# A change to a kernel

A Trainium2 kernel in raw Bass. Each change is traced through the code before it is run; then its result is given, and at the end why.

## The inputs

The reference program's inputs, by name, type and shape:

~~~text
x: float32 [16, 224, 512]
ctx_1024: float32 [16, 750, 512]
L0_xattn_Wq: float32 [512, 512]
L0_xattn_bq: float32 [512]
L0_xattn_Wk: float32 [512, 512]
L0_xattn_bk: float32 [512]
L0_xattn_Wv: float32 [512, 512]
L0_xattn_bv: float32 [512]
L0_xattn_Wo: float32 [512, 512]
L0_xattn_bo: float32 [512]
L0_ffn_w_gate: float32 [1408, 512]
L0_ffn_w_up: float32 [1408, 512]
L0_ffn_w_down: float32 [512, 1408]
~~~

## The kernel

This version passes the check below. Parts that the changes do not touch are left out, as marked.

~~~python
import concourse.bass as bass
from concourse import mybir
from contextlib import ExitStack
F32 = mybir.dt.float32
F32R = mybir.dt.float32r
U32 = mybir.dt.uint32
ALU = mybir.AluOpType
ACT = mybir.ActivationFunctionType
AX = mybir.AxisListType
P = 128
D = 512
KC = D // P
DK = 32
HG = P // DK
NG = D // P
SQ = 224
QH = SQ // 2
SK = 750
KT = 6
KW = SK // KT
SKP = (KT - 1) * KW + P + 1
KSPLIT = (0, 376, SK)
SHIFT = 3 * DK
MT = HG * SQ // P
STK = SHIFT + MT
F = 1408
FC = F // P
CH = (0, 512, 1024, F)
BLK = 16
RAWS = 3
OPERANDS = 6 * KC * D + 2 * KC * SKP + 2 * KC * SQ
EARLY = 2 * 2 * KC * P
GATE_UP = [(n, i) for lo in (0, 4, 8) for n in (0, 1) for i in range(lo, min(lo + 4, FC))]
EPS = 1e-5
PASSES = ((0, 0), (0, 1), (1, 0))
EXP_MASK = 0x7F800000
TIE_DOWN = 1.0 - 2.0 ** -22
ROUND = 1.5 * 2.0 ** 22
QSTEPS = 9
def reached(engine, sem, count):
    if not isinstance(count, int) or count > 0:
        engine.wait_ge(sem, count)
FFN_SLOTS = (0, 1, 3)
PROJECTIONS = ("k", "q", "v", "xt", "out", "turn", "first_turn")
PLACES = (
    {
# ... lines 47 to 50 left out
        "heads": 3.47,
        "heads_hi": 6.91,
        "sum_lo": 8.05,
        "k": (3.01, 5.26),
        "k_lo": (5.47, 7.13),
        "q": 7.96,
        "q_lo": 8.16,
        "v": (1.16, 9.3, 9.64),
        "out": (0.05, 10.75),
        "ctx": (0.05, 6.03, 6.92, 11.12),
        "xt": (0.05, 0.05),
        "xt_lo": (0.1, 5.76),
        "norm": (0.05, 1.32),
# ... lines 64 to 69 left out
    {
# ... lines 71 to 74 left out
        "heads": 5.32,
        "heads_hi": 5.86,
        "sum_lo": 11.9,
        "k": (0.05, 3.03),
        "k_lo": (1.34, 4.97),
        "q": 8.06,
        "q_lo": 8.5,
        "v": (6.67, 8.6, 10.24),
        "out": (0.38, 5.68),
        "ctx": (0.07, 0.07, 0.99, 5.0),
        "xt": (0.05, 0.98),
        "xt_lo": (4.3, 11.83),
        "norm": (1.37, 7.04),
# ... lines 88 to 93 left out
    {
# ... lines 95 to 98 left out
        "heads": 9.13,
        "heads_hi": 8.52,
        "sum_lo": 11.82,
        "k": (5.16, 7.43),
        "k_lo": (5.53, 9.19),
        "q": 8.7,
        "q_lo": 11.71,
        "v": (3.76, 7.05, 10.45),
        "out": (11.12, 11.66),
        "ctx": (0.05, 0.53, 0.64, 0.65),
        "xt": (1.48, 4.23),
        "xt_lo": (1.77, 4.6),
        "norm": (6.27, 11.9),
# ... lines 112 to 117 left out
    {
# ... lines 119 to 122 left out
        "heads": 0.61,
        "heads_hi": 6.62,
        "sum_lo": 9.74,
        "k": (1.19, 6.66),
        "k_lo": (1.54, 7.33),
        "q": 4.22,
        "q_lo": 4.26,
        "v": (2.18, 10.07, 11.51),
        "out": (0.55, 2.42),
        "ctx": (0.61, 0.61, 1.07, 3.43),
        "xt": (5.01, 5.81),
        "xt_lo": (11.02, 11.9),
        "norm": (0.05, 2.44),
# ... lines 136 to 142 left out
def attend_units(g):
    at = PLACES[g % NG]
    return [(place, (kind, g, p)) for kind, places in (("pv", "pv"),) for p, place in enumerate(at[places])]
def slot_units(g, first, last):
    at = PLACES[g]
    placed = [(float(i), ("score", g, i // 4, i % 4)) for i in range(12)]
    def add(where, *units):
        places = where if isinstance(where, tuple) else (where,)
        placed.extend(zip(places, units))
# ... lines 152 to 191 left out
        add(at["add_bias"], ("add_bias", 0))
    if g < 2 or not last:
        add(at["k"], ("k", g + 2, 0), ("k", g + 2, 1))
        add(at["k_lo"], ("k_lo", g + 2, 0), ("k_lo", g + 2, 1))
        add(at["q"], ("q", g + 2))
        add(at["q_lo"], ("q_lo", g + 2))
        add((at["q"] + 0.3, at["q"] + 1.0, at["q"] + 1.7, at["q"] + 2.4), *[("mask_q", g + 2, j) for j in range(HG)])
        ahead, half = g // 2, 1 - g // 2
        add(at["v"], *[("v", ahead, half, 3 * (g % 2) + n) for n in range(3)])
    return [unit for _, unit in sorted(placed, key=lambda item: item[0])]
def last_units():
    placed = [(0, 5.0, ("first_load", 0)), (0, 5.0, ("first_load", 1))]
    placed += [(2, 0.45, ("turn_load", j)) for j in range(RAWS)]
    for j in range(len(GATE_UP) - 1):
        g, at = (2, 1.2 + 1.08 * j) if j < 10 else (3, 0.2 + 1.08 * (j - 10))
# ... lines 207 to 216 left out
    return [[(at, unit) for slot, at, unit in placed if slot == g] for g in range(NG)]
def batch_units(first, last):
    return [u for g in range(NG) for u in slot_units(g, first, last)]
def start_units():
# ... lines 221 to 232 left out
LAST_UNITS = last_units()
END_UNITS = [unit for place, unit in sorted(attend_units(NG - 1), key=lambda item: item[0]) if place >= 12]
END_UNITS += [("turn", 21), ("turn_hi", 21), ("ffn_store", 2), ("first_turn", 1), ("inverse", 3, 0), ("inverse", 3, 1), ("heads", 3), ("heads_hi", 3), ("sum_lo", 3), ("first_turn_hi", 1), ("turn_lo", 21), ("first_turn_lo", 1), ("out", 0, 0), ("out", 0, 1)]
END_UNITS += [("store_x1", 0, 0), ("store_x1", 0, 1)]
def attention(nc, ctx, dram, ident, ln_consts, x1, ffn_raw, ffn_quant, batches, region, ctx_raw, early, gate_up, xqt, fs):
    def sb(name, shape, dt=F32):
        return ctx.enter_context(nc.sbuf_tensor(name, shape, dt))
    def bank(name):
        return ctx.enter_context(nc.psum_tensor(name, [P, 512], F32))
    def sem(name):
        return ctx.enter_context(nc.semaphore(name))
    taken = [0, 0]
    def take(whole, rows, cols):
        n = 0 if whole is region else 1
        at = taken[n]
        taken[n] += rows * cols
        flat = whole[:, at:at + rows * cols]
        return flat if rows == 1 else flat.rearrange("p (r c) -> p r c", r=rows)
    w_hi_lo = [[take(region, KC, D) for h in range(2)] for n in range(3)]
    w_hi_lo.append([sb(f"wo_{h}", [P, KC, D], F32R) for h in ("hi", "lo")])
    W_K, W_Q, W_V, W_O = range(4)
# ... lines 254 to 339 left out
    turned = sem("weight_turned")
    turn_hi = sem("weight_hi_done")
    turn_lo = sem("weight_lo_done")
    STACK_DMAS = 5 * HG
    def index_of(unit, b):
        kind = unit[0]
        if kind == "v":
            return ((b + unit[1]) * 2 + unit[2]) * KT + unit[3]
        per = {"score": 12, "max": 2 * MT, "shift": 1, "k": 2, "q": 1, "pv": 3, "sum": 1}
        if kind in per:
            place = unit[2] * 4 + unit[3] if kind == "score" else unit[2] if len(unit) > 2 else 0
            return (b * NG + unit[1]) * per[kind] + place
        return (b + unit[1]) * {"xt": 2, "out": 2, "ctx": KC}[kind] + unit[2]
    def count(b, *unit):
        return index_of(unit, b) + 1
    def stack_count(b, t):
        return (b * (NG // 2) + t // 2 + 1) * 16 * STACK_DMAS
    def low_count(b, t):
        return (b * NG + t + 1) * 16 * HG
    def freed(engine, unit, b):
        kind = unit[0]
        if kind == "turn":
            engine.wait_ge(turn_lo, unit[1] + 1)
            return
        if kind == "first_turn":
            engine.wait_ge(fs["x_lo"], unit[1] + 1)
            return
        done = {"k": lo_done["k"], "q": lo_done["q"], "xt": lo_done["xt"], "v": v_copied, "out": x1_done,
                "max": max_reduced, "shift": shift_copied}[kind]
        reached(engine, done, count(b, *unit))
    def phases(engine, body):
        body(0, start_units(), [None, None], [None] * 3)
        v_end = [("v", 0, 0, KT - 2), ("v", 0, 0, KT - 1)]
        m_end = [("max", 0, 2 * MT - 2), ("max", 0, 2 * MT - 1), ("shift", 0, 0)]
        body(0, batch_units(True, False), list(v_end), list(m_end))
        for b in range(1, batches - 1):
            body(b, batch_units(False, False), list(v_end), list(m_end))
        body(batches - 1, batch_units(False, True), list(v_end), list(m_end))
        w_last = [u for u in batch_units(False, True) if u[0] in PROJECTIONS][-2:]
        body(batches - 1, END_UNITS, w_last, [None] * 3)
# ... lines 380 to 601 left out
    def _(dve):
        def body(b, units, proj_last, max_last):
            proj = mx = 0
            where = {}
            for u in units:
# ... lines 607 to 704 left out
                elif kind == "first_norm2":
                    dve.wait_ge(fs["pow_steps"], 2 * t + 2)
                    nc.vector.tensor_scalar(xn_whole[:, t, :], xn_whole[:, t, :], first_mean_var[:, t, 0:1],
                                            first_rstd[:, t:t + 1], ALU.subtract, ALU.mult).then_inc(fs["x_normed"], 1)
                elif kind == "first_quant":
                    if u[2] > 1:
                        dve.wait_ge(fs["q_steps"], QSTEPS * t + u[2] - 1)
                    else:
                        dve.wait_ge(fs["x_normed"], t + 1)
                        dve.wait_ge(made["pv"], count(b, "pv", 1, 2))
                    if t == 1 and u[2] == 4:
                        dve.wait_ge(fs["x_turned"], 1)
                    quantize_step(nc, u[2], xn_whole[:, t, :], first_scaled, first_scaled, (first_power, first_round),
                                  first_scales).then_inc(fs["q_steps"], 1)
                elif kind == "first_turn_lo":
                    dve.wait_ge(fs["x_hi"], t + 1)
                    nc.vector.tensor_tensor(xqt[t][1], where[("first_turn", t)][:, :].rearrange("p (c k) -> p c k", c=KC),
                                            xqt[t][0].bitcast(F32), ALU.subtract).then_inc(fs["x_lo"], 1)
                elif kind == "norm2":
                    n = 2 * (b + t) + u[2]
                    dve.wait_ge(pow_steps, 2 * n + 2)
                    nc.vector.tensor_scalar(xn[:, u[2], :], xn[:, u[2], :], mean_var[:, u[2], 0:1],
                                            rstd[:, u[2]:u[2] + 1], ALU.subtract, ALU.mult).then_inc(xn_done, 1)
                elif kind == "out":
                    dve.wait_ge(made["out"], count(b, *u))
# ... lines 730 to 732 left out
                elif kind == "split_w":
                    dve.wait_ge(w_hi_done, t + 1)
                    nc.vector.tensor_tensor(w_hi_lo[t][1][:, :, :], w_raw[t],
                                            w_hi_lo[t][0][:, :, :].bitcast(F32), ALU.subtract).then_inc(w_lo_done, 1)
        for q in q_masked:
            nc.vector.memset(q[:, :, :].bitcast(F32), 0.0).then_inc(masks_zeroed, 1)
        nc.vector.memset(neg_max[:, :], 0.0).then_inc(neg_zeroed, 1)
        nc.vector.memset(ones[:, :], 1.0).then_inc(consts_made, 1)
        nc.vector.memset(ln_consts[:, 0:1], -0.5).then_inc(consts_made, 1)
        nc.vector.memset(ln_consts[:, 1:2], EPS).then_inc(consts_made, 1)
        dve.wait_ge(small_loaded, 64)
        dve.wait_ge(neg_zeroed, 1)
# ... lines 745 to 747 left out
    def _(pool):
        def body(b, units, proj_last, max_last):
            for u in units:
                kind, t = u[0], u[1]
                if kind == "norm":
                    n = 2 * (b + t) + u[2]
                    pool.wait_ge(var_done, n + 1)
                    nc.gpsimd.tensor_tensor(rstd[:, u[2]:u[2] + 1], mean_var[:, u[2], 1:2], ln_consts[0:QH, 1:2],
                                            ALU.add).then_inc(pow_steps, 1)
                    pool.wait_ge(pow_steps, 2 * n + 1)
                    nc.gpsimd.tensor_tensor(rstd[:, u[2]:u[2] + 1], rstd[:, u[2]:u[2] + 1], ln_consts[0:QH, 0:1],
                                            ALU.pow).then_inc(pow_steps, 1)
                elif kind == "first_norm":
                    pool.wait_ge(fs["ln_steps"], 2 * t + 2)
                    nc.gpsimd.tensor_tensor(first_rstd[:, t:t + 1], first_mean_var[:, t, 1:2], ln_consts[:, 1:2],
                                            ALU.add).then_inc(fs["pow_steps"], 1)
                    pool.wait_ge(fs["pow_steps"], 2 * t + 1)
                    nc.gpsimd.tensor_tensor(first_rstd[:, t:t + 1], first_rstd[:, t:t + 1], ln_consts[:, 0:1],
                                            ALU.pow).then_inc(fs["pow_steps"], 1)
                elif kind == "add_bias":
                    reached(pool, res_loaded, 16 * (b + t + 1))
                    for h in range(2):
                        nc.gpsimd.tensor_tensor(res[:, h, :], res[:, h, :], bo_rows[:, :], ALU.add)\
                            .then_inc(bias_added, 1)
        nc.gpsimd.memset(ident[:, :], 0.0).then_inc(ident_made, 1)
        for par in range(2):
            nc.gpsimd.memset(kstack[par][0:SHIFT, :, SK:SKP].bitcast(F32), 0.0).then_inc(pads_zeroed, 1)
        for part in ctx_part:
            nc.gpsimd.memset(part[:, :, SK:SKP].bitcast(F32), 0.0).then_inc(pads_zeroed, 1)
        pool.wait_ge(ident_made, 1)
        nc.gpsimd.affine_select(out=ident[:, :], in_=ident[:, :], compare_op=ALU.not_equal, fill=1.0,
# ... lines 779 to 783 left out
    def _(sp):
        def share_of(weights, m, b):
            return weights[m].rearrange("r c -> (r c)").rearrange("(p b k) -> b p k", p=P, k=share)[
                bass.ds(b, 1), :, :].rearrange("b p k -> (b p) k")
        heads_of = [slice(j * DK, (j + 1) * DK) for j in range(HG)]
        def rows(tensor, b, h=None):
            view = tensor.rearrange("b (h p) d -> b p h d", h=2)
            if h is None:
                return view[bass.ds(b, 1), :, :, :].rearrange("b p h d -> (b p) h d")
            return view[bass.ds(b, 1), :, h, :].rearrange("b p d -> (b p) d")
        def body(b, units, proj_last, max_last):
            for u in units:
# ... lines 796 to 810 left out
                elif kind == "ffn_store":
                    chain = 3 * b + t
                    sp.wait_ge(fw_steps, QSTEPS * (chain + 1))
                    sp.dma_start(share_of(ffn_quant, chain // batches, chain % batches), fw_share[chain % 2][:, :])\
                        .then_inc(fw_stored[chain % 2], 16)
                elif kind == "first_load":
                    sp.wait_ge(made["xt"], 2 * batches)
                    sp.wait_ge(x1_stored, 64)
                    sp.dma_start(xn_whole[:, t, :], x1.rearrange("b s d -> (b s) d").rearrange("(n p) d -> n p d", p=P)[
                        bass.ds(t, 1), :, :].rearrange("a p d -> (a p) d")).then_inc(fs["x_loaded"][t], 16)
                elif kind == "turn_load":
                    if t < 2:
                        sp.wait_ge(fw_stored[t], 16 * batches)
                    n, i = GATE_UP[t]
                    reached(sp, turned, t - RAWS + 1)
                    sp.dma_start(turn_raw[t % RAWS][:, :], ffn_quant[n].rearrange("(i p) k -> i p k", p=P)[
                        bass.ds(i, 1), :, :].rearrange("a p k -> (a p) k")).then_inc(turn_loaded[t % RAWS], 16)
                elif kind == "load_ctx":
                    reached(sp, lo_done["ctx"], KC * (b + t))
# ... lines 830 to 837 left out
                elif kind == "store_x1":
                    reached(sp, x1_done, count(b, "out", t, u[2]))
                    sp.dma_start(rows(x1, b + t, u[2]), res[:, u[2], :]).then_inc(x1_stored, 16)
                elif kind == "stack_low":
                    par = t % 2
# ... lines 843 to 858 left out
def quantize_step(nc, n, x, a, out, work, scales):
    width = x.shape[1]
    nb = width // BLK
    amax, scale, inv = (s[:, 0:nb] for s in scales)
    power, t = (w[:, 0:width] for w in work)
    def blocks(ap):
        return ap.rearrange("p (n k) -> p n k", k=BLK)
    def spread(ap):
        return ap.unsqueeze(2).to_broadcast([P, nb, BLK])
    dve = nc.vector
    if n == 1:
        return dve.tensor_reduce(amax, blocks(x), AX.X, ALU.max, apply_absolute_value=True)
    if n == 2:
        return dve.tensor_scalar(scale, amax, 1.0 / 6.0, 1e-12, ALU.mult, ALU.max)
    if n == 3:
        return dve.reciprocal(inv, scale)
    if n == 4:
        return dve.scalar_tensor_tensor(blocks(a), blocks(x), TIE_DOWN, spread(inv), ALU.mult, ALU.mult)
    if n == 5:
        return dve.tensor_scalar(power.bitcast(U32), a.bitcast(U32), EXP_MASK, None, ALU.bitwise_and)
    if n == 6:
        return dve.tensor_scalar(power, power, 1.0, None, ALU.max)
    if n == 7:
        return dve.scalar_tensor_tensor(t, power, ROUND, a, ALU.mult, ALU.add)
    if n == 8:
        return dve.scalar_tensor_tensor(t, power, -ROUND, t, ALU.mult, ALU.add)
    return dve.tensor_tensor(blocks(out), blocks(t), spread(scale), ALU.mult)
def period_units(n, first=None, left=None):
    def has(k):
        return (first is None or first + k >= 0) and (left is None or k < left)
    def quant(*steps):
        return [("quant", n, s, has(-1), has(2)) for s in steps if has(-1) or has(2)]
    def when(k, *units):
        return list(units) if has(k) else []
    return [*when(3, ("load", n + 3)), *when(0, ("gate_up", n, 0)), *quant(1, 2),
            *when(-3, ("store", n - 3)), *quant(3, 4), *when(-1, ("load_res", n - 1)),
            *when(1, ("turn_x", n + 1)), *when(-2, ("turn_h", n - 2, 0, has(1))),
            *when(3, ("norm", n + 3)), *when(0, ("hidden", n, 0), ("gate_up", n, 1)),
            *quant(5), *when(1, ("turn_x_lo", n + 1)), *quant(6), *when(-2, ("turn_h_lo", n - 2, 0)),
            *when(-2, ("turn_h", n - 2, 1, has(1)), ("down", n - 2, 0), ("turn_h", n - 2, 2, has(1))),
            *quant(7), *when(0, ("hidden", n, 1)), *when(-2, ("turn_h_lo", n - 2, 1)),
            *when(3, ("normalize", n + 3)), *when(0, ("gate_up", n, 2)), *quant(8),
            *when(-2, ("turn_h_lo", n - 2, 2)),  *when(0, ("hidden", n, 2)),
            *when(-2, ("down", n - 2, 1), ("down", n - 2, 2)), *quant(9)]
def ffn_start_units():
    return [("load", 2)] + [("down_load", i) for i in range(RAWS)] + [("norm", 2), ("normalize", 2)]
def with_down(units, turns):
    out = []
    left = list(turns)
    for u in units:
        out.append(u)
        if u[0] == "gate_up":
            now, left = left[:2], left[2:]
            for i in now:
                out += [("down_turn", i)] + ([("down_load", i + RAWS)] if i + RAWS < FC else [])
        if u[0] == "hidden":
            now = [i for i in turns if ("down_turn", i) in out and ("down_turn_lo", i) not in out]
            out += [("down_turn_lo", i) for i in now]
    return out + [("down_turn_lo", i) for i in turns if ("down_turn_lo", i) not in out]
def feed_forward(nc, ctx, x1, out, ffn, ident, ln_consts, tiles, ffn_quant, xqt, fs):
    def sb(name, shape, dt=F32):
        return ctx.enter_context(nc.sbuf_tensor(name, shape, dt))
    def bank(name):
        return ctx.enter_context(nc.psum_tensor(name, [P, 512], F32))
    def sem(name):
        return ctx.enter_context(nc.semaphore(name))
    W = F + D
    xn = [sb(f"f_xn{i}", [P, D]) for i in range(2)]
    hidden = sb("f_hidden", [P, W])
    scaled = sb("f_scaled", [P, W])
    work = [sb(f"f_{n}", [P, W]) for n in ("power", "round")]
    scales = [sb(f"f_{n}", [P, W // BLK]) for n in ("amax", "scale", "inv_scale")]
    quantized = sb("f_quantized", [P, W])
    hqt = [sb(f"f_hqt{h}", [P, FC, P], F32R) for h in range(2)]
    down_raw = [hqt[r // 2][:, (r % 2) * KC:(r % 2 + 1) * KC, :].bitcast(F32) for r in range(RAWS)]
    act_gate = [sb(f"f_act_gate{i}", [P, 512]) for i in range(2)]
    res = [sb(f"f_res{i}", [P, D]) for i in range(2)]
    stats = sb("f_stats", [P, 6])
    mean_var = sb("f_mean_var", [P, 2])
    rstd = sb("f_rstd", [P, 1])
# ... lines 939 to 941 left out
    turn_bank = [bank(f"turn_bank{i}") for i in range(2)]
# ... lines 943 to 949 left out
    q_steps = fs["q_steps"]
    x_turned = fs["x_turned"]
    x_hi = fs["x_hi"]
    x_lo = fs["x_lo"]
    down_loaded = [sem(f"f_down_loaded{r}") for r in range(RAWS)]
    down_turned = sem("f_down_turned")
    down_hi = sem("f_down_hi")
    down_lo = sem("f_down_lo")
    gated = sem("f_gate_up_made")
    silu_done = sem("f_silu_done")
    hidden_done = sem("f_hidden_done")
    h_turned = sem("f_h_turned")
    h_hi = sem("f_h_hi")
    h_lo = sem("f_h_lo")
    down_part = sem("f_down_part")
    y_done = sem("f_y_done")
    def phases(engine, body):
        body(0, ffn_start_units())
        body(0, with_down([u for u in period_units(0, first=0) if u[0] not in ("turn_x", "turn_x_lo")], range(6)))
        body(0, with_down(period_units(1, first=1), range(6, FC)))
        body(0, period_units(2, first=2))
        with engine.Fori(1, tiles // 2 - 2) as i:
            body(i, period_units(1) + period_units(2))
        for n in range(1, 6):
            body(tiles // 2 - 2, period_units(n, left=4 - n))
        body(tiles // 2 - 2, [("store", 3)])
    def quant_count(tile, step):
        return QSTEPS * tile + step
    def chunk(c):
        return slice(CH[c], CH[c + 1])
    def by_chunk(ap):
        return ap.rearrange("p (m k) -> p m k", k=P)
    block = ctx.enter_context(nc.Block())
    @block.sync
    def _(sp):
        batches = x1.shape[0]
        xs = x1.rearrange("b s d -> (b s) d").rearrange("(n p) d -> n p d", p=P)
        ys = out.rearrange("b s d -> (b s) d").rearrange("(n p) d -> n p d", p=P)
        def body(i, units):
            for kind, n, *_rest in units:
                tile = 2 * i + n
                if kind == "load":
                    reached(sp, x_normed, tile - 1)
                    sp.dma_start(xn[n % 2][:, :], xs[bass.ds(tile, 1), :, :].rearrange("a p d -> (a p) d"))\
                        .then_inc(x_loaded[n % 2], 16)
                elif kind == "down_load":
                    if n == 0:
                        sp.wait_ge(fs["x1_stored"], 32 * batches)
                        for par in range(2):
                            sp.wait_ge(fs["fw_stored"][par], 16 * 3 * batches // 2)
                    reached(sp, down_turned, n - RAWS + 1)
                    sp.dma_start(down_raw[n % RAWS], ffn_quant[2].rearrange("(m p) (j k) -> j p m k", p=P, k=P)[
                        bass.ds(n, 1), :, :, :].rearrange("a p m k -> (a p) m k")).then_inc(down_loaded[n % RAWS], 16)
                elif kind == "load_res":
                    reached(sp, stored[n % 2], 16 * (i + n // 2))
                    sp.dma_start(res[n % 2][:, :], xs[bass.ds(tile, 1), :, :].rearrange("a p d -> (a p) d"))\
                        .then_inc(res_loaded[n % 2], 16)
                elif kind == "store":
                    reached(sp, y_done, tile + 1)
                    sp.dma_start(ys[bass.ds(tile, 1), :, :].rearrange("a p d -> (a p) d"), res[n % 2][:, :])\
                        .then_inc(stored[n % 2], 16)
        phases(sp, body)
        for par in range(2):
            sp.wait_ge(stored[par], 16 * (tiles // 2))
    @block.tensor
    def _(pe):
        def body(i, units):
            for kind, n, *rest in units:
                tile = 2 * i + n
                if kind == "turn_x":
                    reached(pe, q_steps, quant_count(tile, QSTEPS))
                    reached(pe, x_lo, tile)
                    reached(pe, h_lo, 3 * (tile - 4) + 2)
                    for c in range(KC):
                        col = F + c * P
                        last = nc.tensor.transpose(turn_bank[0][:, c * P:(c + 1) * P], quantized[:, col:col + P],
                                                   ident[:, :])
                    last.then_inc(x_turned, 1)
                elif kind == "down_turn":
                    pe.wait_ge(down_loaded[n % RAWS], 16 * (n // RAWS) + 16)
                    reached(pe, down_lo, n - 1)
                    for c in range(KC):
                        last = nc.tensor.transpose(down_bank[n % 2][:, c * P:(c + 1) * P], down_raw[n % RAWS][:, c, :],
                                                   ident[:, :])
                    last.then_inc(down_turned, 1)
                elif kind == "gate_up":
                    c = rest[0]
                    q = 3 * tile + c
                    par = (3 * n + c) % 2
                    w = CH[c + 1] - CH[c]
                    reached(pe, x_lo, tile + 1)
                    reached(pe, hidden_done, q - 1)
                    for m, banks in ((0, gate_bank), (1, up_bank)):
                        k = 0
                        for kc in range(KC):
                            for xs_, ws in PASSES:
                                last = nc.tensor.matmul(banks[par][:, 0:w], xqt[n % 2][xs_][:, kc, :],
                                                        ffn[m][ws][:, kc, chunk(c)], start=(k == 0), stop=(k == 11))
                                k += 1
                    last.then_inc(gated, 1)
                elif kind == "turn_h":
                    c, after_x = rest
                    q = 3 * tile + c
                    reached(pe, q_steps, quant_count(tile + 3, QSTEPS))
                    reached(pe, h_lo, q - 1 if c else q)
                    if c == 1 and after_x:
                        reached(pe, x_lo, tile + 4)
                    for m in range(CH[c] // P, CH[c + 1] // P):
                        col = m * P - CH[c]
                        last = nc.tensor.transpose(turn_bank[1 - c % 2][:, col:col + P],
                                                   quantized[:, m * P:(m + 1) * P], ident[:, :])
                    last.then_inc(h_turned, 1)
                elif kind == "down":
                    c = rest[0]
                    q = 3 * tile + c
                    reached(pe, h_lo, q + 1)
                    if c == 0:
                        reached(pe, y_done, tile)
                        pe.wait_ge(down_lo, FC)
                    for m in range(CH[c] // P, CH[c + 1] // P):
                        for k, (hs, ws) in enumerate(PASSES):
                            last = nc.tensor.matmul(down_bank[n % 2][:, :], hqt[hs][:, m, :], ffn[2][ws][:, m, :],
                                                    start=(m == 0 and k == 0), stop=(m == FC - 1 and k == 2))
                    last.then_inc(down_part, 1)
        phases(pe, body)
    @block.scalar
    def _(act):
        def body(i, units):
            for kind, n, *rest in units:
                tile = 2 * i + n
                if kind == "turn_x":
                    act.wait_ge(x_turned, tile + 1)
                    nc.scalar.activation(xqt[n % 2][0][:, :, :], by_chunk(turn_bank[0][:, :]),
                                         ACT.Copy).then_inc(x_hi, 1)
                elif kind == "down_turn":
                    act.wait_ge(down_turned, n + 1)
                    nc.scalar.activation(ffn[2][0][:, n, :].rearrange("p (m k) -> p m k", m=KC),
                                         by_chunk(down_bank[n % 2][:, :]), ACT.Copy).then_inc(down_hi, 1)
                elif kind == "gate_up":
                    c = rest[0]
                    q = 3 * tile + c
                    par = (3 * n + c) % 2
                    w = CH[c + 1] - CH[c]
                    act.wait_ge(gated, q + 1)
                    reached(act, hidden_done, q - 1)
                    nc.scalar.activation(act_gate[par][:, 0:w], gate_bank[par][:, 0:w],
                                         ACT.Silu).then_inc(silu_done, 1)
                elif kind == "turn_h":
                    c = rest[0]
                    q = 3 * tile + c
                    w = CH[c + 1] - CH[c]
                    act.wait_ge(h_turned, q + 1)
                    reached(act, down_part, q - 2)
                    nc.scalar.activation(hqt[0][:, CH[c] // P:CH[c + 1] // P, :],
                                         by_chunk(turn_bank[1 - c % 2][:, 0:w]), ACT.Copy).then_inc(h_hi, 1)
        phases(act, body)
    @block.gpsimd
    def _(pool):
        def body(i, units):
            for kind, n, *_rest in units:
                tile = 2 * i + n
                if kind == "norm":
                    pool.wait_ge(ln_steps, 2 * tile + 2)
                    nc.gpsimd.tensor_tensor(rstd[:, :], mean_var[:, 1:2], ln_consts[:, 1:2],
                                            ALU.add).then_inc(pow_steps, 1)
                    pool.wait_ge(pow_steps, 2 * tile + 1)
                    nc.gpsimd.tensor_tensor(rstd[:, :], rstd[:, :], ln_consts[:, 0:1],
                                            ALU.pow).then_inc(pow_steps, 1)
        phases(pool, body)
    @block.vector
    def _(dve):
        def body(i, units):
            for kind, n, *rest in units:
# ... lines 1123 to 1129 left out
                elif kind == "normalize":
                    dve.wait_ge(pow_steps, 2 * tile + 2)
                    nc.vector.tensor_scalar(hidden[:, F:W], xn[n % 2][:, :], mean_var[:, 0:1], rstd[:, :],
                                            ALU.subtract, ALU.mult).then_inc(x_normed, 1)
                elif kind == "quant":
                    step, with_h, with_x = rest
                    if step > 1:
                        dve.wait_ge(q_steps, quant_count(tile + 2, step - 1))
                    else:
                        if with_x:
                            reached(dve, x_normed, tile + 3)
                        if with_h:
                            reached(dve, hidden_done, 3 * tile)
                    if step == QSTEPS and with_x:
                        reached(dve, x_turned, tile + 2)
                    if step == QSTEPS and with_h:
                        reached(dve, h_turned, 3 * (tile - 1))
                    cols = slice(0 if with_h else F, W if with_x else F)
                    blks = slice(cols.start // BLK, cols.stop // BLK)
                    quantize_step(nc, step, hidden[:, cols], scaled[:, cols], quantized[:, cols],
                                  [w[:, cols] for w in work], [s[:, blks] for s in scales]).then_inc(q_steps, 1)
                elif kind == "down_turn_lo":
                    dve.wait_ge(down_hi, n + 1)
                    nc.vector.tensor_tensor(ffn[2][1][:, n, :].rearrange("p (m k) -> p m k", m=KC),
                                            by_chunk(down_bank[n % 2][:, :]),
                                            ffn[2][0][:, n, :].rearrange("p (m k) -> p m k", m=KC).bitcast(F32),
                                            ALU.subtract).then_inc(down_lo, 1)
                elif kind == "turn_x_lo":
                    dve.wait_ge(x_hi, tile + 1)
                    nc.vector.tensor_tensor(xqt[n % 2][1][:, :, :], by_chunk(turn_bank[0][:, :]),
                                            xqt[n % 2][0][:, :, :].bitcast(F32), ALU.subtract).then_inc(x_lo, 1)
                elif kind == "hidden":
                    c = rest[0]
                    par = (3 * n + c) % 2
                    w = CH[c + 1] - CH[c]
                    dve.wait_ge(silu_done, 3 * tile + c + 1)
                    if c == 0:
                        dve.wait_ge(q_steps, quant_count(tile + 2, 4))
                    nc.vector.tensor_tensor(hidden[:, chunk(c)], act_gate[par][:, 0:w], up_bank[par][:, 0:w],
                                            ALU.mult).then_inc(hidden_done, 1)
                elif kind == "turn_h_lo":
                    c = rest[0]
                    w = CH[c + 1] - CH[c]
                    part = slice(CH[c] // P, CH[c + 1] // P)
                    dve.wait_ge(h_hi, 3 * tile + c + 1)
                    nc.vector.tensor_tensor(hqt[1][:, part, :], by_chunk(turn_bank[1 - c % 2][:, 0:w]),
                                            hqt[0][:, part, :].bitcast(F32), ALU.subtract).then_inc(h_lo, 1)
                elif kind == "store":
                    dve.wait_ge(down_part, 3 * tile + 3)
                    dve.wait_ge(res_loaded[n % 2], 16 * (i + n // 2) + 16)
                    nc.vector.tensor_tensor(res[n % 2][:, :], down_bank[n % 2][:, :], res[n % 2][:, :],
                                            ALU.add).then_inc(y_done, 1)
        phases(dve, body)
def cross_attention_ffn(nc, dram, out):
    batches = dram["x"].shape[0]
    x1 = nc.dram_tensor("x1_scratch", (batches, SQ, D), F32, kind="Internal").ap()
    ffn_raw = [dram[n] for n in ("gate", "up", "down")]
    ffn_quant = [nc.dram_tensor(f"ffn_quant{n}", w.shape, F32, kind="Internal").ap() for n, w in enumerate(ffn_raw)]
    with ExitStack() as whole:
        def keep(name, shape, dt=F32):
            return whole.enter_context(nc.sbuf_tensor(name, shape, dt))
        ident = keep("ident", [P, P])
        ln_consts = keep("ln_consts", [P, 2])
        with ExitStack() as ctx:
            region = ctx.enter_context(nc.sbuf_tensor("attention_operands", [P, OPERANDS], F32R))
            ctx_raw = ctx.enter_context(nc.sbuf_tensor("ctx_raw", [P, KC, SK], F32))
        gate_up_whole = keep("gate_up", [P, OPERANDS + KC * SK], F32R)
        early = keep("early", [P, EARLY + 2 * P], F32R)
        gate_up = [[gate_up_whole[:, (2 * n + h) * KC * F:(2 * n + h + 1) * KC * F].rearrange("p (c f) -> p c f", c=KC)
                    for h in range(2)] for n in range(2)]
        xqt = [[early[:, (2 * i + h) * KC * P:(2 * i + h + 1) * KC * P].rearrange("p (c k) -> p c k", c=KC)
                for h in range(2)] for i in range(2)]
        def sem(name):
            return whole.enter_context(nc.semaphore(name))
        fs = {n: sem(f"f_{n}") for n in ("ln_steps", "pow_steps", "x_normed", "q_steps", "x_turned", "x_hi", "x_lo",
                                         "x1_stored")}
        fs["x_loaded"] = [sem(f"f_x_loaded{i}") for i in range(2)]
        fs["fw_stored"] = [sem(f"fw_share_stored{i}") for i in range(2)]
        with ExitStack() as ctx:
            attention(nc, ctx, dram, ident, ln_consts, x1, ffn_raw, ffn_quant, batches, region, ctx_raw, early, gate_up,
                      xqt, fs)
        down = [keep(f"ffn_down_{h}", [P, FC, D], F32R) for h in ("hi", "lo")]
        with ExitStack() as ctx:
            feed_forward(nc, ctx, x1, out, [*gate_up, down], ident, ln_consts, batches * SQ // P, ffn_quant, xqt, fs)
def kernel(x, ctx_1024, L0_xattn_Wq, L0_xattn_bq, L0_xattn_Wk, L0_xattn_bk, L0_xattn_Wv, L0_xattn_bv,
           L0_xattn_Wo, L0_xattn_bo, L0_ffn_w_gate, L0_ffn_w_up, L0_ffn_w_down):
    import numpy as np
    import concourse.bacc as bacc
    from concourse.bass_utils import run_bass_kernel_spmd
    nc = bacc.Bacc("TRN2", target_bir_lowering=False, num_devices=1, dynamic_dma_scratch_size=2048)
    batches = x.shape[0]
    def turned(w):
        return np.ascontiguousarray(np.asarray(w).T.reshape(KC, P, D).transpose(1, 0, 2))
    def columns(b):
        return np.ascontiguousarray(np.asarray(b).reshape(KC, P).T)
    arrays = {
        "x": np.ascontiguousarray(x),
        "ctx": np.ascontiguousarray(np.asarray(ctx_1024).reshape(batches, SK, KC, P).transpose(0, 3, 2, 1)),
        "wq": turned(L0_xattn_Wq), "wk": turned(L0_xattn_Wk), "wv": turned(L0_xattn_Wv), "wo": turned(L0_xattn_Wo),
        "bq": columns(L0_xattn_bq), "bk": columns(L0_xattn_bk), "bv": columns(L0_xattn_bv),
        "bo": np.ascontiguousarray(L0_xattn_bo),
        "gate": np.ascontiguousarray(L0_ffn_w_gate), "up": np.ascontiguousarray(L0_ffn_w_up),
        "down": np.ascontiguousarray(L0_ffn_w_down),
    }
    dram = {n: nc.dram_tensor(f"in_{n}", a.shape, mybir.dt.from_np(a.dtype), kind="ExternalInput").ap()
            for n, a in arrays.items()}
    out = nc.dram_tensor("out_0", x.shape, F32, kind="ExternalOutput").ap()
    cross_attention_ffn(nc, dram, out)
    result = run_bass_kernel_spmd(nc, [{f"in_{n}": a for n, a in arrays.items()}], core_ids=[0])
    return result.results[0]["out_0"]
~~~

## The check

Each version is built for the chip and then run in the instruction-level simulator with its race detector on. The run must end, and the outputs must be finite and agree with the reference within bounds. A version can fail by a data race, a semaphore race, a deadlock, NaN or inf, wrong values, a read of memory that it has not written, or a refusal by the build. The simulator fills memory that was never written with NaN and refuses most reads of bytes that still belong to an earlier tile.

## Change 1, to the kernel above

~~~diff
--- before.py
+++ after.py
@@ -54,6 +54,7 @@
         "k": (3.01, 5.26),
         "k_lo": (5.47, 7.13),
         "q": 7.96,
+        "mask": (8.26, 8.96, 9.66, 10.36),
         "q_lo": 8.16,
         "v": (1.16, 9.3, 9.64),
         "out": (0.05, 10.75),
@@ -78,6 +79,7 @@
         "k": (0.05, 3.03),
         "k_lo": (1.34, 4.97),
         "q": 8.06,
+        "mask": (8.36, 9.06, 9.76, 10.46),
         "q_lo": 8.5,
         "v": (6.67, 8.6, 10.24),
         "out": (0.38, 5.68),
@@ -102,6 +104,7 @@
         "k": (5.16, 7.43),
         "k_lo": (5.53, 9.19),
         "q": 8.7,
+        "mask": (9.0, 9.7, 10.4, 11.1),
         "q_lo": 11.71,
         "v": (3.76, 7.05, 10.45),
         "out": (11.12, 11.66),
@@ -126,6 +129,7 @@
         "k": (1.19, 6.66),
         "k_lo": (1.54, 7.33),
         "q": 4.22,
+        "mask": (4.52, 5.22, 5.92, 6.62),
         "q_lo": 4.26,
         "v": (2.18, 10.07, 11.51),
         "out": (0.55, 2.42),
@@ -195,7 +199,7 @@
         add(at["k_lo"], ("k_lo", g + 2, 0), ("k_lo", g + 2, 1))
         add(at["q"], ("q", g + 2))
         add(at["q_lo"], ("q_lo", g + 2))
-        add((at["q"] + 0.3, at["q"] + 1.0, at["q"] + 1.7, at["q"] + 2.4), *[("mask_q", g + 2, j) for j in range(HG)])
+        add(at["mask"], *[("mask_q", g + 2, j) for j in range(HG)])
         ahead, half = g // 2, 1 - g // 2
         add(at["v"], *[("v", ahead, half, 3 * (g % 2) + n) for n in range(3)])
     return [unit for _, unit in sorted(placed, key=lambda item: item[0])]
@@ -883,23 +887,29 @@
     if n == 8:
         return dve.scalar_tensor_tensor(t, power, -ROUND, t, ALU.mult, ALU.add)
     return dve.tensor_tensor(blocks(out), blocks(t), spread(scale), ALU.mult)
-def period_units(n, first=None, left=None):
+def period_units(n, first=None, left=None, last_spread=None):
     def has(k):
         return (first is None or first + k >= 0) and (left is None or k < left)
     def quant(*steps):
         return [("quant", n, s, has(-1), has(2)) for s in steps if has(-1) or has(2)]
     def when(k, *units):
         return list(units) if has(k) else []
-    return [*when(3, ("load", n + 3)), *when(0, ("gate_up", n, 0)), *quant(1, 2),
-            *when(-3, ("store", n - 3)), *quant(3, 4), *when(-1, ("load_res", n - 1)),
-            *when(1, ("turn_x", n + 1)), *when(-2, ("turn_h", n - 2, 0, has(1))),
-            *when(3, ("norm", n + 3)), *when(0, ("hidden", n, 0), ("gate_up", n, 1)),
-            *quant(5), *when(1, ("turn_x_lo", n + 1)), *quant(6), *when(-2, ("turn_h_lo", n - 2, 0)),
-            *when(-2, ("turn_h", n - 2, 1, has(1)), ("down", n - 2, 0), ("turn_h", n - 2, 2, has(1))),
-            *quant(7), *when(0, ("hidden", n, 1)), *when(-2, ("turn_h_lo", n - 2, 1)),
-            *when(3, ("normalize", n + 3)), *when(0, ("gate_up", n, 2)), *quant(8),
-            *when(-2, ("turn_h_lo", n - 2, 2)),  *when(0, ("hidden", n, 2)),
-            *when(-2, ("down", n - 2, 1), ("down", n - 2, 2)), *quant(9)]
+    spread = [("strips", n, has(-1), has(2))] if has(-1) or has(2) else []
+    bounce = [("bounce", n, has(-1), has(2))] if has(-1) or has(2) else []
+    return [*when(3, ("load", n + 3)), *when(1, ("x_hi", n + 1)), *when(-2, *[("h_hi", n - 2, c) for c in range(3)]),
+            *when(0, ("gate_up", n, 0)), *quant(1, 2, 3, 4),
+            *when(-2, *[("h_lo", n - 2, c) for c in range(3)]), *when(1, ("x_lo", n + 1)),
+            *quant(5, 6), *when(3, ("norm", n + 3)), *quant(7), *when(0, ("hidden", n, 0), ("gate_up", n, 1)),
+            *when(-3, ("store", n - 3)), *when(-1, ("load_res", n - 1)), *quant(8), *when(3, ("normalize", n + 3)), *quant(9),
+            *when(0, ("hidden", n, 1), ("gate_up", n, 2)), *(spread if last_spread is None or n <= last_spread else []),
+            *when(-2, *[("down", n - 2, c) for c in range(3)]), *when(0, ("hidden", n, 2)),
+            *(bounce if last_spread is None or n <= last_spread else [])]
+def tail_units(n):
+    quant = [("quant", n, s, True, False) for s in range(1, QSTEPS + 1)] if n == 4 else []
+    return [("turn_h", n - 2, 0), ("turn_h", n - 2, 1), *quant[:4],
+            ("store", n - 3), *([("load_res", n - 1)] if n == 4 else []), ("turn_h_lo", n - 2, 0), ("down", n - 2, 0), ("turn_h_lo", n - 2, 1),
+            ("turn_h", n - 2, 2), ("down", n - 2, 1), *quant[4:6], ("turn_h_lo", n - 2, 2),
+            ("down", n - 2, 2), *quant[6:]]
 def ffn_start_units():
     return [("load", 2)] + [("down_load", i) for i in range(RAWS)] + [("norm", 2), ("normalize", 2)]
 def with_down(units, turns):
@@ -915,7 +925,7 @@
             now = [i for i in turns if ("down_turn", i) in out and ("down_turn_lo", i) not in out]
             out += [("down_turn_lo", i) for i in now]
     return out + [("down_turn_lo", i) for i in turns if ("down_turn_lo", i) not in out]
-def feed_forward(nc, ctx, x1, out, ffn, ident, ln_consts, tiles, ffn_quant, xqt, fs):
+def feed_forward(nc, ctx, x1, out, ffn, ident, ln_consts, tiles, ffn_quant, strips_dram, xqt, fs):
     def sb(name, shape, dt=F32):
         return ctx.enter_context(nc.sbuf_tensor(name, shape, dt))
     def bank(name):
@@ -923,12 +933,16 @@
     def sem(name):
         return ctx.enter_context(nc.semaphore(name))
     W = F + D
+    WC = W // P
     xn = [sb(f"f_xn{i}", [P, D]) for i in range(2)]
     hidden = sb("f_hidden", [P, W])
     scaled = sb("f_scaled", [P, W])
     work = [sb(f"f_{n}", [P, W]) for n in ("power", "round")]
     scales = [sb(f"f_{n}", [P, W // BLK]) for n in ("amax", "scale", "inv_scale")]
     quantized = sb("f_quantized", [P, W])
+    in_squares = quantized[:, :].rearrange("p (k c j) -> p c k j", c=HG, j=DK)
+    strips = sb("f_strips", [P, HG, WC, DK])
+    turned = sb("f_turned", [P, HG, WC, DK])
     hqt = [sb(f"f_hqt{h}", [P, FC, P], F32R) for h in range(2)]
     down_raw = [hqt[r // 2][:, (r % 2) * KC:(r % 2 + 1) * KC, :].bitcast(F32) for r in range(RAWS)]
     act_gate = [sb(f"f_act_gate{i}", [P, 512]) for i in range(2)]
@@ -959,24 +973,35 @@
     silu_done = sem("f_silu_done")
     hidden_done = sem("f_hidden_done")
     h_turned = sem("f_h_turned")
+    strips_made = sem("f_strips_made")
+    strips_stored = sem("f_strips_stored")
+    turned_loaded = sem("f_turned_loaded")
     h_hi = sem("f_h_hi")
     h_lo = sem("f_h_lo")
     down_part = sem("f_down_part")
     y_done = sem("f_y_done")
     def phases(engine, body):
         body(0, ffn_start_units())
-        body(0, with_down([u for u in period_units(0, first=0) if u[0] not in ("turn_x", "turn_x_lo")], range(6)))
+        body(0, with_down([u for u in period_units(0, first=0) if u[0] not in ("x_hi", "x_lo")], range(6)))
         body(0, with_down(period_units(1, first=1), range(6, FC)))
         body(0, period_units(2, first=2))
-        with engine.Fori(1, tiles // 2 - 2) as i:
+        for i in range(1, tiles // 2 - 2):
             body(i, period_units(1) + period_units(2))
-        for n in range(1, 6):
-            body(tiles // 2 - 2, period_units(n, left=4 - n))
+        for n in range(1, 4):
+            body(tiles // 2 - 2, period_units(n, left=4 - n, last_spread=2))
+        for n in range(4, 6):
+            body(tiles // 2 - 2, tail_units(n))
         body(tiles // 2 - 2, [("store", 3)])
     def quant_count(tile, step):
         return QSTEPS * tile + step
     def chunk(c):
         return slice(CH[c], CH[c + 1])
+    def chunks_of(with_h, with_x):
+        return slice(0 if with_h else FC, WC if with_x else FC)
+    def turned_chunks(lo, hi):
+        return turned[:, :, lo:hi, :].rearrange("p g k j -> p k g j")
+    def in_strips(ap):
+        return ap.rearrange("p k (g j) -> p k g j", j=DK)
     def by_chunk(ap):
         return ap.rearrange("p (m k) -> p m k", k=P)
     block = ctx.enter_context(nc.Block())
@@ -1004,6 +1029,20 @@
                     reached(sp, stored[n % 2], 16 * (i + n // 2))
                     sp.dma_start(res[n % 2][:, :], xs[bass.ds(tile, 1), :, :].rearrange("a p d -> (a p) d"))\
                         .then_inc(res_loaded[n % 2], 16)
+                elif kind == "bounce":
+                    part = chunks_of(*_rest)
+                    there = strips_dram[n % 2]
+                    sp.wait_ge(strips_made, tile + 1)
+                    reached(sp, turned_loaded, 16 * HG * (tile - 1))
+                    sp.dma_start(there.rearrange("p (c k j) -> p c k j", c=HG, j=DK)[:, :, part, :],
+                                 strips[:, :, part, :]).then_inc(strips_stored, 16)
+                    sp.wait_ge(strips_stored, 16 * (tile + 1))
+                    sp.wait_ge(x_lo, tile + 2)
+                    reached(sp, h_lo, 3 * (tile - 1))
+                    for c in range(HG):
+                        sp.dma_start(turned[c * DK:(c + 1) * DK, :, part, :], there.rearrange(
+                            "(g i) (c k j) -> c i g k j", i=DK, c=HG, j=DK)[bass.ds(c, 1), :, :, part, :].rearrange(
+                                "a i g k j -> (a i) g k j")).then_inc(turned_loaded, 16)
                 elif kind == "store":
                     reached(sp, y_done, tile + 1)
                     sp.dma_start(ys[bass.ds(tile, 1), :, :].rearrange("a p d -> (a p) d"), res[n % 2][:, :])\
@@ -1016,16 +1055,7 @@
         def body(i, units):
             for kind, n, *rest in units:
                 tile = 2 * i + n
-                if kind == "turn_x":
-                    reached(pe, q_steps, quant_count(tile, QSTEPS))
-                    reached(pe, x_lo, tile)
-                    reached(pe, h_lo, 3 * (tile - 4) + 2)
-                    for c in range(KC):
-                        col = F + c * P
-                        last = nc.tensor.transpose(turn_bank[0][:, c * P:(c + 1) * P], quantized[:, col:col + P],
-                                                   ident[:, :])
-                    last.then_inc(x_turned, 1)
-                elif kind == "down_turn":
+                if kind == "down_turn":
                     pe.wait_ge(down_loaded[n % RAWS], 16 * (n // RAWS) + 16)
                     reached(pe, down_lo, n - 1)
                     for c in range(KC):
@@ -1048,12 +1078,10 @@
                                 k += 1
                     last.then_inc(gated, 1)
                 elif kind == "turn_h":
-                    c, after_x = rest
+                    c = rest[0]
                     q = 3 * tile + c
-                    reached(pe, q_steps, quant_count(tile + 3, QSTEPS))
-                    reached(pe, h_lo, q - 1 if c else q)
-                    if c == 1 and after_x:
-                        reached(pe, x_lo, tile + 4)
+                    pe.wait_ge(q_steps, quant_count(tile + 3, QSTEPS))
+                    pe.wait_ge(h_lo, q - 1 if c else q)
                     for m in range(CH[c] // P, CH[c + 1] // P):
                         col = m * P - CH[c]
                         last = nc.tensor.transpose(turn_bank[1 - c % 2][:, col:col + P],
@@ -1077,10 +1105,21 @@
         def body(i, units):
             for kind, n, *rest in units:
                 tile = 2 * i + n
-                if kind == "turn_x":
-                    act.wait_ge(x_turned, tile + 1)
-                    nc.scalar.activation(xqt[n % 2][0][:, :, :], by_chunk(turn_bank[0][:, :]),
+                if kind == "x_hi":
+                    act.wait_ge(turned_loaded, 16 * HG * (tile - 1))
+                    reached(act, gated, 3 * (tile - 1))
+                    nc.scalar.activation(in_strips(xqt[n % 2][0]), turned_chunks(FC, WC),
                                          ACT.Copy).then_inc(x_hi, 1)
+                elif kind == "h_hi":
+                    c = rest[0]
+                    q = 3 * tile + c
+                    if c == 0:
+                        act.wait_ge(turned_loaded, 16 * HG * (tile + 2))
+                        act.wait_ge(down_turned, FC)
+                    reached(act, down_part, q - 2)
+                    lo, hi = CH[c] // P, CH[c + 1] // P
+                    nc.scalar.activation(in_strips(hqt[0][:, lo:hi, :]), turned_chunks(lo, hi),
+                                         ACT.Copy).then_inc(h_hi, 1)
                 elif kind == "down_turn":
                     act.wait_ge(down_turned, n + 1)
                     nc.scalar.activation(ffn[2][0][:, n, :].rearrange("p (m k) -> p m k", m=KC),
@@ -1098,7 +1137,7 @@
                     c = rest[0]
                     q = 3 * tile + c
                     w = CH[c + 1] - CH[c]
-                    act.wait_ge(h_turned, q + 1)
+                    act.wait_ge(h_turned, q + 1 - 3 * (tiles - 2))
                     reached(act, down_part, q - 2)
                     nc.scalar.activation(hqt[0][:, CH[c] // P:CH[c + 1] // P, :],
                                          by_chunk(turn_bank[1 - c % 2][:, 0:w]), ACT.Copy).then_inc(h_hi, 1)
@@ -1140,10 +1179,10 @@
                             reached(dve, x_normed, tile + 3)
                         if with_h:
                             reached(dve, hidden_done, 3 * tile)
-                    if step == QSTEPS and with_x:
-                        reached(dve, x_turned, tile + 2)
-                    if step == QSTEPS and with_h:
-                        reached(dve, h_turned, 3 * (tile - 1))
+                    if step == QSTEPS and (with_x or n < 4):
+                        reached(dve, strips_made, tile)
+                    elif step == QSTEPS:
+                        dve.wait_ge(h_turned, 3)
                     cols = slice(0 if with_h else F, W if with_x else F)
                     blks = slice(cols.start // BLK, cols.stop // BLK)
                     quantize_step(nc, step, hidden[:, cols], scaled[:, cols], quantized[:, cols],
@@ -1154,10 +1193,21 @@
                                             by_chunk(down_bank[n % 2][:, :]),
                                             ffn[2][0][:, n, :].rearrange("p (m k) -> p m k", m=KC).bitcast(F32),
                                             ALU.subtract).then_inc(down_lo, 1)
-                elif kind == "turn_x_lo":
+                elif kind == "strips":
+                    part = chunks_of(*rest)
+                    dve.wait_ge(q_steps, quant_count(tile + 2, QSTEPS))
+                    reached(dve, strips_stored, 16 * tile)
+                    nc.vector.transpose(strips[:, :, part, :], in_squares[:, :, part, :]).then_inc(strips_made, 1)
+                elif kind == "x_lo":
                     dve.wait_ge(x_hi, tile + 1)
-                    nc.vector.tensor_tensor(xqt[n % 2][1][:, :, :], by_chunk(turn_bank[0][:, :]),
-                                            xqt[n % 2][0][:, :, :].bitcast(F32), ALU.subtract).then_inc(x_lo, 1)
+                    nc.vector.tensor_tensor(in_strips(xqt[n % 2][1]), turned_chunks(FC, WC),
+                                            in_strips(xqt[n % 2][0]).bitcast(F32), ALU.subtract).then_inc(x_lo, 1)
+                elif kind == "h_lo":
+                    c = rest[0]
+                    dve.wait_ge(h_hi, 3 * tile + c + 1)
+                    lo, hi = CH[c] // P, CH[c + 1] // P
+                    nc.vector.tensor_tensor(in_strips(hqt[1][:, lo:hi, :]), turned_chunks(lo, hi),
+                                            in_strips(hqt[0][:, lo:hi, :]).bitcast(F32), ALU.subtract).then_inc(h_lo, 1)
                 elif kind == "hidden":
                     c = rest[0]
                     par = (3 * n + c) % 2
@@ -1184,6 +1234,7 @@
     batches = dram["x"].shape[0]
     x1 = nc.dram_tensor("x1_scratch", (batches, SQ, D), F32, kind="Internal").ap()
     ffn_raw = [dram[n] for n in ("gate", "up", "down")]
+    strips_dram = [nc.dram_tensor(f"strips{i}_scratch", (P, F + D), F32, kind="Internal").ap() for i in range(2)]
     ffn_quant = [nc.dram_tensor(f"ffn_quant{n}", w.shape, F32, kind="Internal").ap() for n, w in enumerate(ffn_raw)]
     with ExitStack() as whole:
         def keep(name, shape, dt=F32):
@@ -1210,7 +1261,7 @@
                       xqt, fs)
         down = [keep(f"ffn_down_{h}", [P, FC, D], F32R) for h in ("hi", "lo")]
         with ExitStack() as ctx:
-            feed_forward(nc, ctx, x1, out, [*gate_up, down], ident, ln_consts, batches * SQ // P, ffn_quant, xqt, fs)
+            feed_forward(nc, ctx, x1, out, [*gate_up, down], ident, ln_consts, batches * SQ // P, ffn_quant, strips_dram, xqt, fs)
 def kernel(x, ctx_1024, L0_xattn_Wq, L0_xattn_bq, L0_xattn_Wk, L0_xattn_bk, L0_xattn_Wv, L0_xattn_bv,
            L0_xattn_Wo, L0_xattn_bo, L0_ffn_w_gate, L0_ffn_w_up, L0_ffn_w_down):
     import numpy as np
~~~

### Trace

1. The diff in order:
   - `PLACES` gains `"mask"`, and `slot_units` reads it.
   - `period_units` is reordered. `turn_x`/`turn_h` become `x_hi`, `h_hi`, `x_lo`, `h_lo`, plus `strips` and `bounce`. `tail_units` is new.
   - New SBUF tensors are `strips` and `turned`. New semaphores are `strips_made`, `strips_stored` and `turned_loaded`.
   - `Fori` becomes a Python loop, and the end is split into periods and tails.
   - SP gains the bounce. PE loses `turn_x`. ACT gains `x_hi`/`h_hi` and rebases `h_turned`. DVE changes the step 9 waits and gains `strips`, `x_lo`, `h_lo`.
   - Two DRAM scratch tensors `strips_dram` are added and passed on.

2. Masks. Slot 0: 7.96 plus 0.3, 1.0, 1.7, 2.4 is 8.26, 8.96, 9.66, 10.36. Slots 1 to 3 agree likewise. A float tie is possible in slot 3, where 6.62 also belongs to `heads_hi`. The body that handles these units is partly left out; at most two adjacent units swap. No fault is shown by the printed lines.

3. Space. W = 1920 and WC = 15, so each new tensor takes 4·15·32·4 = 7680 bytes.
   - Kept: ident 512, ln_consts 8, gate_up (20112+3000)·4 = 92448, early 9216, down 45056; sum 147240.
   - Feed-forward before: xn 4096, hidden 7680, scaled 7680, work 15360, scales 1440, quantized 7680, hqt 11264, act_gate 4096, res 4096, small 36; sum 63428.
   - With 15360 added the total is 226028 bytes, under 100 more for 32-byte rounding.
   - The Trainium skill's SBUF page gives 224 KiB active less the descriptor scratch, which this kernel sets to 2048: 229376 − 2048 = 227328. About 1200 bytes remain. Lines 939 to 941 are left out and could hold more; the named but undeclared tensors used nearby are PSUM banks.

4. Does the route really transpose?
   - `in_squares[p,c,k,j]` is `quantized[p, 128k+32c+j]`. The VectorE page says its transpose works in 32×32 blocks, so `strips[32g+i,c,k,j] = quantized[32g+j, 128k+32c+i]`.
   - The load places `there[(g i),(c k j)]` at `turned[32c+i,g,k,j]`. That is token 32g+j, feature 32c+i of chunk k.
   - `turned_chunks` reorders to `p k g j` and `in_strips` views the target the same way. The value is the full transpose.
   - Partitions stay in dim 0 on both SBUF sides, at starts 0, 32, 64, 96. Each engine operand has at most three free dims. ACT and DVE read SBUF, which is legal.

5. Which tile is in each bounce? Period n quantizes h of n−1 and x of n+2. Period 0 has `has(-1)` false, so part is chunks 11 to 15; quantized F:W was just written, and nothing unwritten is read. Period 1 moves 0:15. In the last iteration n=2 has `has(2)` false and moves 0:11. In period 3 `last_spread=2` removes both units.

6. Do the reader counts match? x tile X comes from bounce X−2, so X−1 bounces are needed: `16 * HG * (tile - 1)`. For X=2 this is 64. h tile t comes from bounce t+1: `64*(t+2)`, 128 for t=0 at period 2. Both equal 64 times the period. At the last period 3, h tile tiles−3 wants 64(tiles−1), which is exactly bounces 0 to tiles−2.

7. Can `turned` be overwritten early? Bounce n waits `x_lo >= tile + 2`, counting two first tiles: X=n+1 is finished. `h_lo >= 3*(tile-1)` means h n−2 is finished. Period 0 wants x_lo 2, already met by `first_turn_lo`. Both low-part reads follow their high-part reads through `x_hi`/`h_hi`, so ACT's reads are also covered.

8. Could four DMAs on one semaphore satisfy a wait with the wrong increments? The DMA page warns of that. ACT's wait for 64n precedes x_hi of period n, hence x_lo n+2, hence the issue of bounce n's loads. In the last bounce, n=2, x_lo of x tile 3 exists. Only full totals are waited. For DRAM reuse, bounce n waits 64(n−1), covering n−2, on the same half. `strips_stored` is waited by SP before the loads read DRAM, and DVE waits 16·tile before rewriting `strips`; the next increment needs `strips_made` tile+1, after that wait.

9. Quantized reuse: step 9 at period n waits `strips_made >= tile`, the transpose of period n−1. At n=3 this is tiles−1, reached by n=2. At tail n=4 `with_x` is false and n is not below 4, so `h_turned >= 3`, the three transposes of h tile 2. Removing the `x_turned` wait is harmless because PE no longer reads the x part.

10. xqt and hqt reuse: x_hi waits `gated 3*(tile-1)`, gate_up of X−2 complete. h_hi waits `down_part q-2`, the same chunk's previous down. hqt aliases `down_raw`; c=0 waits `down_turned >= 11`, and h_lo follows h_hi.

11. Is there a cycle inside a middle period? DVE: quants 1–4 need hidden of the previous period; h_lo and x_lo need ACT copies, which need the previous bounce. ACT queues those copies before its Silu work. Hidden 0 follows. Gate_up 2 needs hidden 0, and hidden 1 needs only gate_up 1. Down c=0 needs y_done of n−3, queued on DVE before. Strips comes before hidden 2, whose gate_up 2 precedes the downs on PE. SP waits at the bounce last, after load, store and load_res. No back edge appears.

12. Start with `with_down`: down_turn 2 needs down_lo 1, queued after hidden 0. Period 0 turns 0 to 5 and queues loads up to 8 before its bounce; period 1 finishes 9 and 10. `hidden` 0 waits step 4 of the same period, queued earlier. `normalize` comes after quant 8, so step 4's read of x has completed.

13. Tail: after period 3 q_steps is 18+9·tiles, exactly `quant_count(tiles+1, 9)` for turn_h 2; n=4 adds nine for turn_h 3. `h_turned` starts at 0, and q+1−3(tiles−2) gives 1, 2, 3, then 4 to 6. h_lo is 3(tiles−2) on entry. Bank 1 serves c=0 and 2; c=2 waits q−1, chunk 0's low part. Load_res 3 follows store 1 on SP, and store 2 finds load_res 2 from period 3.

14. The unrolled loop keeps the bounds `1` to `tiles // 2 - 2` exclusive, the latter used next by the closing calls. Counts become integers with the same values.

15. Weighing: counts, layout and order agree throughout. What remains is tight space and the builder's acceptance of a multi-dim DVE transpose, on which the Trainium skill does not say more. The riskiest access is the bounce's overwrite of `turned`, closed by `sp.wait_ge(x_lo, tile + 2)` with `reached(sp, h_lo, 3 * (tile - 1))`. The forecast is a pass.

Verdict before the run: it passes the check (chance of passing: 77 in 100).

### Result

The version passed the check. It also gave the right result on a Trainium2 chip.

## Why change 1 passed

A near version deadlocked:

~~~text
DeadlockException: Deadlock detected!
simulate(): machine quiescent with 62 timeline(s) still parked — deadlock:
  core 0 I-24780: parked on SemWait { wait: SyncWait { sync_type: semaphore, id: 175, ant_name: Some("f_stored0"), wait_mode: sem_ge_imm, wait_value: Some(16), wait_reg: None }, receive_overhead_ns: 0 }
  core 0 I-25676: parked on SemWait { wait: SyncWait { sync_type: semaphore, id: 185, ant_name: Some("f_hidden_done"), wait_mode: sem_ge_imm, wait_value: Some(13), wait_reg: None }, receive_overhead_ns: 29 }
~~~

From that version to this one:

~~~diff
--- before.py
+++ after.py
@@ -898,8 +898,8 @@
     bounce = [("bounce", n, has(-1), has(2))] if has(-1) or has(2) else []
     return [*when(3, ("load", n + 3)), *when(1, ("x_hi", n + 1)), *when(-2, *[("h_hi", n - 2, c) for c in range(3)]),
-            *when(0, ("gate_up", n, 0)), *quant(1, 2, 3, 4), *when(-1, ("load_res", n - 1)),
+            *when(0, ("gate_up", n, 0)), *quant(1, 2, 3, 4),
             *when(-2, *[("h_lo", n - 2, c) for c in range(3)]), *when(1, ("x_lo", n + 1)),
             *quant(5, 6), *when(3, ("norm", n + 3)), *quant(7), *when(0, ("hidden", n, 0), ("gate_up", n, 1)),
-            *when(-3, ("store", n - 3)), *quant(8), *when(3, ("normalize", n + 3)), *quant(9),
+            *when(-3, ("store", n - 3)), *when(-1, ("load_res", n - 1)), *quant(8), *when(3, ("normalize", n + 3)), *quant(9),
             *when(0, ("hidden", n, 1), ("gate_up", n, 2)), *(spread if last_spread is None or n <= last_spread else []),
             *when(-2, *[("down", n - 2, c) for c in range(3)]), *when(0, ("hidden", n, 2)),
@@ -907,6 +907,6 @@
 def tail_units(n):
     quant = [("quant", n, s, True, False) for s in range(1, QSTEPS + 1)] if n == 4 else []
-    return [("turn_h", n - 2, 0), ("turn_h", n - 2, 1), *([("load_res", n - 1)] if n == 4 else []), *quant[:4],
-            ("store", n - 3), ("turn_h_lo", n - 2, 0), ("down", n - 2, 0), ("turn_h_lo", n - 2, 1),
+    return [("turn_h", n - 2, 0), ("turn_h", n - 2, 1), *quant[:4],
+            ("store", n - 3), *([("load_res", n - 1)] if n == 4 else []), ("turn_h_lo", n - 2, 0), ("down", n - 2, 0), ("turn_h_lo", n - 2, 1),
             ("turn_h", n - 2, 2), ("down", n - 2, 1), *quant[4:6], ("turn_h_lo", n - 2, 2),
             ("down", n - 2, 2), *quant[6:]]
~~~

The place most easily broken is the order of two units on the SP queue. `load_res` of tile T waits `reached(sp, stored[n % 2], 16 * (i + n // 2))`, which counts every earlier store of that parity, tile T−2 included. In `period_units` T is n−1, so the store it needs is `("store", n - 3)`, and SP issues that store itself. The passing order `*when(-3, ("store", n - 3)), *when(-1, ("load_res", n - 1))` issues it first, and `tail_units` does the same for n = 4.

The near version put `load_res` first. In the fourth period (i = 1, n = 1) tile 2 waits 16·(1 + 0) = 16 on `f_stored0`, while store 0 stands behind it. That is the parked wait. SP then never reaches bounce 3, so `x_hi` of tile 5 lacks its 16·4·4 = 256, and DVE stops at `h_lo` or `x_lo` of period 4, before hidden 0 of tile 4. `f_hidden_done` 13 is likely PE's gate_up with q = 3·4 + 2 = 14, waiting q − 1. The message gives neither engine's name.

The deciding rule comes from the code and message: an in-order queue cannot wait for a DMA that it issues later.

The trace in hindsight. The forecast was right. Steps 11 and 13 came nearest to the risk shown by the near run: step 11 lists "load, store and load_res" and step 13 says "Load_res 3 follows store 1 on SP". Neither quotes the `stored` wait that makes this order necessary, so it was recorded without its reason.

Recounted and holding: 226028 bytes in step 3 for the printed tensors, bounce totals in steps 6 to 8, and `q_steps` 18+9·tiles in step 13. Steps 2 and 3 rested partly on left-out lines. The result settles the space doubt and the builder's acceptance of the multi-dim `nc.vector.transpose`; the chip's right result covers the layout argument of step 4.

To carry over. When units are reordered on a DMA-issuing queue, resolve each buffer-reuse wait that a DMA of the same queue meets to that exact DMA and check that the queue issues it earlier, in the steady periods and in the tail.
